# Reordering the start of the edge phase and the hand-over to the aggregation phase: earlier one-hots, later evacuation of raw transposes, and relocated column sums

A Trainium2 kernel in raw Bass, reviewed for correctness before it was run.

## The reference

~~~python
import numpy as np
import jax
import jax.numpy as jnp
def _softmax(x, axis=-1):
    return jax.nn.softmax(x, axis=axis)
def _gelu(x):
    return jax.nn.gelu(x, approximate=True)
def _silu(x):
    return jax.nn.silu(x)
def _sigmoid(x):
    return jax.nn.sigmoid(x)
def _layernorm(x, axis=-1, eps=1e-05):
    m = jnp.mean(x, axis=axis, keepdims=True)
    v = jnp.var(x, axis=axis, keepdims=True)
    return (x - m) / jnp.sqrt(v + eps)
def _scatter_add(tgt, idx, src, axis=0):
    return tgt.at[idx].add(src)
def _segment_sum(src, seg, n):
    return jax.ops.segment_sum(src, seg, n)
kernel_name = 'mk_gnn_ffn_d1_gnn_r64_52285f'
def setup_inputs(seed: int=0):
    np.random.seed(seed)
    _w = jnp.asarray
    def _rec_inputs():
        import jax
        import jax.numpy as jnp
        _gk = jax.random.key(seed)
        x = -0.000125 + 0.9999 * jax.random.normal(jax.random.fold_in(_gk, 1), (1024, 512), jnp.float32)
        src = jax.random.randint(jax.random.fold_in(_gk, 2), (16384,), 0, 1024, jnp.int32)
        dst = jax.random.randint(jax.random.fold_in(_gk, 3), (16384,), 0, 1024, jnp.int32)
        _o = jnp.argsort(dst, stable=True)
        src = src[_o]
        dst = dst[_o]
        edge_weight = jax.random.uniform(jax.random.fold_in(_gk, 12), (16384,), jnp.float32, 0.0, 0.999998)
        return (x, src, dst, edge_weight)
    x, src, dst, edge_weight = _rec_inputs()
    def _L0_gnn_setup():
        import jax, jax.numpy as jnp
        import numpy as np
        N_NODES = 1024
        key = jax.random.key(seed)
        k1, k2, k3, k4, k5 = jax.random.split(key, 5)
        in_dim, out_dim, n_edges = (512, 512, 8192)
        H = jax.random.normal(k1, (N_NODES, in_dim), dtype=jnp.float32)
        stdv = 1.0 / np.sqrt(out_dim)
        W = jax.random.uniform(k2, (in_dim, out_dim), minval=-stdv, maxval=stdv, dtype=jnp.float32)
        bias = jnp.zeros((out_dim,), dtype=jnp.float32)
        edge_row = jax.random.randint(k3, (n_edges,), 0, N_NODES, dtype=jnp.int32)
        edge_col = jax.random.randint(k4, (n_edges,), 0, N_NODES, dtype=jnp.int32)
        edge_val = jax.random.uniform(k5, (n_edges,), dtype=jnp.float32)
        return {'H': H, 'W': W, 'bias': bias, 'edge_row': edge_row, 'edge_col': edge_col, 'edge_val': edge_val}
    _L0_gnn_all = _L0_gnn_setup()
    _L0_gnn_in = {k: v for k, v in _L0_gnn_all.items() if k in ('W', 'bias')}
    del _L0_gnn_all
    def _L0_ffn_setup():
        import jax, jax.numpy as jnp
        import numpy as np
        B, S, D = (1, 64, 512)
        E, K, H = (64, 2, 256)
        HS = 32
        EPS = 1e-05
        key = jax.random.key(seed)
        ks = jax.random.split(key, 16)
        n = lambda k, shp, s=0.02: jax.random.normal(k, shp, dtype=jnp.float32) * s
        return {'x': jax.random.normal(ks[0], (B, S, D), dtype=jnp.float32), 'Wg': n(ks[1], (E, D)), 'bg': n(ks[2], (E,)), 'gamma': 1.0 + n(ks[3], (E, D)), 'beta': n(ks[4], (E, D)), 'W1': n(ks[5], (E, D, H)), 'b1': n(ks[6], (E, H)), 'W3': n(ks[7], (E, D, H)), 'b3': n(ks[8], (E, H)), 'W2': n(ks[9], (E, H, D)), 'b2': n(ks[10], (E, D)), 'gs': 1.0 + n(ks[11], (D,)), 'bs': n(ks[11], (D,)), 'Ws1': n(ks[12], (D, HS)), 'bs1': n(ks[12], (HS,)), 'Ws3': n(ks[13], (D, HS)), 'bs3': n(ks[13], (HS,)), 'Ws2': n(ks[14], (HS, D)), 'bs2': n(ks[15], (D,))}
    _L0_ffn_all = _L0_ffn_setup()
    _L0_ffn_in = {k: v for k, v in _L0_ffn_all.items() if k in ('Wg', 'bg', 'gamma', 'beta', 'W1', 'b1', 'W3', 'b3', 'W2', 'b2', 'gs', 'bs', 'Ws1', 'bs1', 'Ws3', 'bs3', 'Ws2', 'bs2')}
    del _L0_ffn_all
    return {'x': x, 'src': src, 'dst': dst, 'edge_weight': edge_weight, 'L0_gnn_W': _L0_gnn_in['W'], 'L0_gnn_bias': _L0_gnn_in['bias'], 'L0_ffn_Wg': _L0_ffn_in['Wg'], 'L0_ffn_bg': _L0_ffn_in['bg'], 'L0_ffn_gamma': _L0_ffn_in['gamma'], 'L0_ffn_beta': _L0_ffn_in['beta'], 'L0_ffn_W1': _L0_ffn_in['W1'], 'L0_ffn_b1': _L0_ffn_in['b1'], 'L0_ffn_W3': _L0_ffn_in['W3'], 'L0_ffn_b3': _L0_ffn_in['b3'], 'L0_ffn_W2': _L0_ffn_in['W2'], 'L0_ffn_b2': _L0_ffn_in['b2'], 'L0_ffn_gs': _L0_ffn_in['gs'], 'L0_ffn_bs': _L0_ffn_in['bs'], 'L0_ffn_Ws1': _L0_ffn_in['Ws1'], 'L0_ffn_bs1': _L0_ffn_in['bs1'], 'L0_ffn_Ws3': _L0_ffn_in['Ws3'], 'L0_ffn_bs3': _L0_ffn_in['bs3'], 'L0_ffn_Ws2': _L0_ffn_in['Ws2'], 'L0_ffn_bs2': _L0_ffn_in['bs2']}
def reference(x, src, dst, edge_weight, L0_gnn_W, L0_gnn_bias, L0_ffn_Wg, L0_ffn_bg, L0_ffn_gamma, L0_ffn_beta, L0_ffn_W1, L0_ffn_b1, L0_ffn_W3, L0_ffn_b3, L0_ffn_W2, L0_ffn_b2, L0_ffn_gs, L0_ffn_bs, L0_ffn_Ws1, L0_ffn_bs1, L0_ffn_Ws3, L0_ffn_bs3, L0_ffn_Ws2, L0_ffn_bs2):
    import jax
    import jax.numpy as jnp
    def _L0_gnn_ref(H, W, bias, edge_row, edge_col, edge_val):
        import jax, jax.numpy as jnp
        import numpy as np
        N_NODES = 1024
        HW = H @ W
        msgs = edge_val[:, None] * HW[edge_col]
        out = jax.ops.segment_sum(msgs, edge_row, num_segments=N_NODES)
        out = out + bias
        return jax.nn.relu(out)
    def _L0_ffn_ref(x, Wg, bg, gamma, beta, W1, b1, W3, b3, W2, b2, gs, bs, Ws1, bs1, Ws3, bs3, Ws2, bs2):
        import jax, jax.numpy as jnp
        import numpy as np
        B, S, D = (1, 64, 512)
        E, K, H = (64, 2, 256)
        HS = 32
        EPS = 1e-05
        shape = x.shape
        xt = x.reshape(-1, D)
        T = xt.shape[0]
        scores = jax.nn.sigmoid(xt @ Wg.T + bg)
        w, idx = jax.lax.top_k(scores, K)
        w = w / w.sum(-1, keepdims=True)
        cw = jnp.zeros((T, E), xt.dtype).at[jnp.arange(T)[:, None], idx].add(w)
        mu = xt.mean(-1, keepdims=True)
        var = ((xt - mu) ** 2).mean(-1, keepdims=True)
        nx = (xt - mu) * jax.lax.rsqrt(var + EPS)
        W1p = gamma[:, :, None] * W1
        b1p = b1 + jnp.einsum('ed,edh->eh', beta, W1)
        W3p = gamma[:, :, None] * W3
        b3p = b3 + jnp.einsum('ed,edh->eh', beta, W3)
        h1 = jnp.einsum('td,edh->eth', nx, W1p) + b1p[:, None, :]
        h3 = jnp.einsum('td,edh->eth', nx, W3p) + b3p[:, None, :]
        h = jax.nn.silu(h1) * h3
        hw = h * cw.T[:, :, None]
        y = jnp.einsum('eth,ehd->td', hw, W2) + cw @ b2
        nxs = nx * gs + bs
        hs = jax.nn.silu(nxs @ Ws1 + bs1) * (nxs @ Ws3 + bs3)
        z = hs @ Ws2 + bs2
        return (y + z).reshape(shape)
    x = x + _L0_gnn_ref(_layernorm(x, axis=-1), L0_gnn_W, L0_gnn_bias, src, dst, edge_weight)
    x = x + _L0_ffn_ref(_layernorm(x, axis=-1)[None], L0_ffn_Wg, L0_ffn_bg, L0_ffn_gamma, L0_ffn_beta, L0_ffn_W1, L0_ffn_b1, L0_ffn_W3, L0_ffn_b3, L0_ffn_W2, L0_ffn_b2, L0_ffn_gs, L0_ffn_bs, L0_ffn_Ws1, L0_ffn_bs1, L0_ffn_Ws3, L0_ffn_bs3, L0_ffn_Ws2, L0_ffn_bs2)[0]
    return x
_drawn_inputs = setup_inputs
def setup_inputs(seed=0):
    import zlib
    import numpy as np
    out = dict(_drawn_inputs(seed))
    spreads = {'L0_gnn_bias': (0.0, 0.1)}
    factors = {'L0_ffn_Wg': 2.8,
     'L0_ffn_bg': 8.0,
     'L0_ffn_gamma': 8.0,
     'L0_ffn_beta': 8.0,
     'L0_ffn_W1': 3.243,
     'L0_ffn_b1': 8.0,
     'L0_ffn_W3': 3.181,
     'L0_ffn_b3': 8.0,
     'L0_ffn_W2': 3.184,
     'L0_ffn_b2': 5.57,
     'L0_ffn_gs': 8.0,
     'L0_ffn_bs': 8.0,
     'L0_ffn_Ws1': 6.345,
     'L0_ffn_bs1': 8.0,
     'L0_ffn_Ws3': 6.176,
     'L0_ffn_bs3': 8.0,
     'L0_ffn_Ws2': 6.207,
     'L0_ffn_bs2': 3.941}
    for name, (base, spread) in spreads.items():
        noise = np.random.default_rng([zlib.crc32(name.encode()), seed]).standard_normal(out[name].shape)
        drawn = base * np.exp(spread * noise) if base else spread * noise
        out[name] = jnp.asarray(drawn.astype(out[name].dtype))
    for name, factor in factors.items():
        out[name] = (out[name] * factor).astype(out[name].dtype)
    return out
~~~

## The kernel before

This version passed the check below.

Parts that the change does not touch are left out, as marked.

~~~python
import numpy as np
import concourse.bass as bass
from concourse import mybir
from contextlib import ExitStack
N, D = 1024, 512
EDGES = 16384
EXPERTS, HID, HS = 64, 256, 32
EPS = 1e-5
P = 128
NB = N // P
DC = D // P
HC = HID // P
TILES = EDGES // P
WIN = 16
QUAD = 4
QUADS = TILES // QUAD
SPAN = 48
TW, QW = WIN * 8, SPAN * 8
TOP = (N + WIN) * 8 - QW
POOL_M = 1
CAP = 80
ROUNDS = -(-N // CAP)
LIST = ROUNDS * CAP
REC = 4
RING = 8
GROUPS = EXPERTS // RING
XG, AHEAD = 8, 6
YS = 4
NOWHERE = 60000.0
def moe_gnn(nc, x, src, dst, ew, W, bias, Wg, bg, gamma, beta, W1, b1, W3, b3, W2, b2,
            gs, bs, Ws1, bs1, Ws3, bs3, Ws2, bs2, out):
    f32, i32, u32, bf16 = mybir.dt.float32, mybir.dt.int32, mybir.dt.uint32, mybir.dt.bfloat16
    ALU = mybir.AluOpType
    ACT = mybir.ActivationFunctionType
    AX = mybir.AxisListType.X
    ds = bass.ds
    ctx = ExitStack()
    with ctx:
        def sb(name, shape, dt=f32):
            return ctx.enter_context(nc.sbuf_tensor(name, shape, dt))
        def sem(name):
            return ctx.enter_context(nc.semaphore(name))
        nx_rows = nc.dram_tensor("nx_rows", (N, D), f32).ap()
        slots = nc.dram_tensor("slots", (EXPERTS * LIST, REC), f32).ap()
        y_rows = nc.dram_tensor("y_rows", (2 * N, D), f32).ap()
        w13 = sb("w13", [P, RING, 2, DC, HID])
        w2 = sb("w2", [P, RING, HC, D])
        X = sb("X", [P, NB, D])
        A = sb("A", [P, (N + WIN) * 8])
        HW = sb("HW", [P, NB, D])
        GW = sb("GW", [P, DC, D])
        osl = sb("osl", [P, 2, 8, P])
        M = sb("M", [P, 2, QUAD, P])
        xh = sb("xh", [P, 2, D])
        xhT = sb("xhT", [P, 2, DC, P])
        AT = sb("AT", [P, 2, NB, P])
# ... lines 57 to 74 left out
        R = sb("R", [P, DC, P])
# ... lines 76 to 108 left out
        C = GW[:, 1, 128:192]
# ... lines 110 to 128 left out
        L = late[0:EXPERTS, o:o + CAP * REC]
        o += CAP * REC
        TOK = late[0:CAP, o:o + 64].bitcast(i32)
        DROW = late[0:CAP, o + 64:o + 128].bitcast(i32)
        CW = late[0:CAP, o + 128:o + 192]
# ... lines 134 to 155 left out
        bank = [ctx.enter_context(nc.psum_tensor(f"bank{i}", [P, 512], f32)) for i in range(8)]
        route_bank = [bank[7]] * (NB - 1) + [bank[0]]
        z_bank = [bank[i] for i in (2, 3, 4, 2, 4, 3, 5, 7)]
        edges_in, gw_in, raw_in, small_in, ws_in = (sem(s) for s in (
            "edges_in", "gw_in", "raw_in", "small_in", "ws_in"))
        x_in = [sem(f"x_in{i}") for i in range(4)]
        late_in = sem("late_in")
        consts = sem("consts")
        sentinel_out = sem("sentinel_out")
        dve_chain = sem("dve_chain")
        act_chain = sem("act_chain")
        pool_chain = sem("pool_chain")
        edge_prepped = sem("edge_prepped")
        edges_transposed = sem("edges_transposed")
        edges_ready = sem("edges_ready")
        base_ready, base_ps = sem("base_ready"), sem("base_ps")
        rounds_ready = sem("rounds_ready")
        raw_transposed = sem("raw_transposed")
        raw_evac = sem("raw_evac")
        wsb_ready = sem("wsb_ready")
        sums_done = sem("sums_done")
        stats_ready = sem("stats_ready")
        rstd_ready = sem("rstd_ready")
        xh_ready = sem("xh_ready")
        xhT_ps = sem("xhT_ps")
        xhT_ready = sem("xhT_ready")
        hw_ps = sem("hw_ps")
        hw_ready = sem("hw_ready")
        key_copied, osl_chain, m_pool = sem("key_copied"), sem("osl_chain"), sem("m_pool")
        osl_ready = sem("osl_ready")
        m_ready = sem("m_ready")
        quad_done = [sem("first_quad_done"), sem("second_quad_done")]
        a_chain = sem("a_chain")
        win_chain = sem("win_chain")
        at_ps = sem("at_ps")
# ... lines 191 to 215 left out
        held = sem("held")
        def hold(engine):
            engine.sem_inc(held, 1)
        W1v = W1.rearrange("e (p c) h -> e p (c h)", c=DC)
# ... lines 220 to 223 left out
        def _(sp):
# ... lines 225 to 235 left out
            sp.dma_start(gs4[:, 1, :], bs.rearrange("(p c) -> p c", c=DC)).then_inc(small_in, 16)
            sp.dma_start(bc[:, 0:64], bg.partition_broadcast(P)).then_inc(small_in, 16)
            sp.dma_start(bc[:, 64:96], bs1.partition_broadcast(P)).then_inc(small_in, 16)
            sp.dma_start(bc[:, 96:128], bs3.partition_broadcast(P)).then_inc(small_in, 16)
            sp.dma_start(Ws[:, :, 0:32], Ws1.rearrange("(p c) n -> p c n", c=DC)).then_inc(ws_in, 16)
            sp.dma_start(Ws[:, :, 32:64], Ws3.rearrange("(p c) n -> p c n", c=DC)).then_inc(ws_in, 16)
# ... lines 242 to 250 left out
            for u in range(RING):
                load_expert(u, u)
            sp.wait_ge(edges_ready, 3)
            sp.dma_start(biasB, bias.partition_broadcast(P)).then_inc(late_in, 16)
            sp.dma_start(stackB[0:64, :], b2).then_inc(late_in, 16)
# ... lines 256 to 290 left out
        def _(pool):
            g = nc.gpsimd
            g.memset(ones[:, :], 1.0).then_inc(consts, 1)
            pool.wait_ge(consts, 1)
            g.affine_select(out=ident[:, :], in_=ones[:, :], pattern=[[-1, P]], compare_op=ALU.is_equal,
# ... lines 296 to 309 left out
            pool_n = [0]
            def link(ins):
                pool_n[0] += 1
                ins.then_inc(pool_chain, 1)
# ... lines 314 to 319 left out
            inverse_deviations(range(0, 2), 1)
            pool.wait_ge(edges_ready, 1)
            R1 = pool.value_load(rounds_sb[0:1, 0:1], min_val=1, max_val=N // WIN)
            def pair(r, j, first):
                half = (r * (NB // 2) + j) * 4
                for h in range(4):
                    if not first or h >= 2:
                        pool.wait_ge(m_pool, (half + (h - 1)) * 2)
                        hold(pool)
                    g.tensor_copy(key8[h % 2], eT[:, 0, ds(j * 32 + 8 * h, 8)]).then_inc(key_copied, 1)
                    g.tensor_copy(w8[h % 2], eT[:, 2, ds(j * 32 + 8 * h, 8)]).then_inc(key_copied, 1)
                    pool.wait_ge(key_copied, (half + (h + 1)) * 2)
                    for q in (2 * h, 2 * h + 1):
                        if not first or q >= 4:
                            pool.wait_ge(quad_done[q % 2], half + (q // 2 - 1))
                        elif q == 2:
                            pool.wait_ge(raw_transposed, 2)
                        hold(pool)
                        for k in range(POOL_M):
# ... lines 339 to 345 left out
            pool.wait_ge(ws_in, 32)
            pool.wait_ge(raw_transposed, 2)
            for c in range(DC):
                g.tensor_scalar(R[:, c, 64:128], Ws[:, c, :], gs4[:, 0, c:c + 1], None, ALU.mult)
                ins = g.tensor_scalar(Wsb[:, c, :], Ws[:, c, :], gs4[:, 1, c:c + 1], None, ALU.mult)
            ins.then_inc(wsb_ready, 1)
            with pool.Fori(1, NB // 2) as j:
                pair(0, j, False)
# ... lines 354 to 359 left out
            def scatter_records(s):
# ... lines 361 to 363 left out
                for k in range(2):
                    g.indirect_dma_start(slots, bass.IndirectOffsetOnAxis(ap=slot[:, s, k:k + 1], axis=0),
                                         rec[:, s, k, :], None).then_inc(rec_out[s % 2], 16)
            pool.wait_ge(edges_ready, 3)
            link(g.affine_select(out=before, in_=ones[:, :], pattern=[[1, P]], compare_op=ALU.is_gt,
                                 fill=0.0, base=0, channel_multiplier=-1))
# ... lines 370 to 392 left out
            def scatter(u, count):
                pool.wait_ge(y_ready, count)
                hold(pool)
                g.indirect_dma_start(y_rows, bass.IndirectOffsetOnAxis(ap=idx_s[:, u:u + 1], axis=0), ysb[u % YS], None,
                                     bounds_check=2 * N - 1, oob_is_err=False).then_inc(y_out[u % YS], 16)
            with pool.Fori(0, R2) as r:
                pool.wait_ge(list_ready, r + 1)
                hold(pool)
                g.tensor_copy(idx_g[:, 0:AHEAD], TOK[:, 0:AHEAD]).then_inc(idx_copied, 1)
                pool.wait_ge(idx_copied, r * (2 * GROUPS + 1) + 1)
                hold(pool)
                for u in range(AHEAD):
                    gather(u, u)
                def group(gi, first, last):
                    n = RING if last else RING + AHEAD
                    base = r * EXPERTS + gi * RING
                    for b in range(AHEAD):
                        pool.wait_ge(xg_in[b], (r * GROUPS + gi + 1) * 16)
                    hold(pool)
                    g.tensor_copy(idx_g[:, 0:n], TOK[:, ds(gi * RING, n)]).then_inc(idx_copied, 1)
                    if not first:
                        for b in range(YS):
                            pool.wait_ge(y_out[b], (r * (EXPERTS // YS) + gi * (RING // YS)) * 16)
                        hold(pool)
                    g.tensor_copy(idx_s[:, :], DROW[:, ds(gi * RING, RING)]).then_inc(idx_copied, 1)
                    pool.wait_ge(idx_copied, r * (2 * GROUPS + 1) + gi * 2 + 3)
                    hold(pool)
                    for u in range(RING):
                        if not (last and u >= RING - AHEAD):
                            if not first or u + AHEAD >= XG:
                                pool.wait_ge(xe_ps, base + (u + AHEAD - XG + 1))
                                hold(pool)
                            gather(u + AHEAD, (u + AHEAD) % XG)
                        if u:
                            scatter(u - 1, base + u)
                    scatter(RING - 1, base + RING)
                group(0, True, False)
                with pool.Fori(1, GROUPS - 1) as gi:
                    group(gi, False, False)
                group(GROUPS - 1, False, True)
                for b in range(YS):
                    pool.wait_ge(y_out[b], (r + 1) * (16 * EXPERTS // YS))
        @block.scalar
        def _(act):
            a = nc.scalar
            a.memzero(A[:, :]).then_inc(a_chain, 4)
            act.wait_ge(raw_transposed, 1)
            a.copy(R[:, :, 0:64], bank[2][:, 0:256].rearrange("p (c e) -> p c e", c=DC)).then_inc(raw_evac, 1)
            a.copy(gT[:, :, :].rearrange("p c e -> p (c e)"), bank[2][:, 256:512]).then_inc(raw_evac, 1)
            act.wait_ge(raw_transposed, 2)
            a.copy(bT[:, :, :].rearrange("p c e -> p (c e)"), bank[3][:, 0:256]).then_inc(raw_evac, 1)
            a.copy(b13T[:, :, :, :].rearrange("p a m e -> p (a m e)"), bank[3][:, 256:512]).then_inc(raw_evac, 1)
            act.wait_ge(edges_ready, 1)
            R1 = act.value_load(rounds_sb[0:1, 0:1], min_val=1, max_val=N // WIN)
            def one_hots(half, j, h, first):
                if not first or h >= 2:
                    act.wait_ge(quad_done[1], half + (h - 1))
                for k in range(8):
                    ins = a.activation(osl[:, h % 2, k, :], iota[:, :], ACT.Abs, bias=eT[:, 1, ds(j * 32 + 8 * h + k, 1)])
                ins.then_inc(osl_chain, 1)
                act.wait_ge(osl_chain, half + (h + 1))
                a.activation(osl[:, h % 2, :, :], osl[:, h % 2, :, :], ACT.Relu, scale=-1.0, bias=1.0).then_inc(osl_ready, 1)
            def x_transposed(g, u):
                act.wait_ge(xhT_ps, g + 1)
                a.copy(xhT[:, u, :, :].rearrange("p c n -> p (c n)"), bank[4 + u][:, :]).then_inc(xhT_ready, 1)
            def x_times_w(g, u):
                act.wait_ge(hw_ps, g + 1)
                act.wait_ge(sentinel_out, 16)
                a.copy(HW[:, ds(g, 1), :].rearrange("p a n -> p (a n)"), bank[6 + u][:, :]).then_inc(hw_ready, 1)
            def pair(j, last):
                half = j * 4
                x_transposed(j * 2, 0)
                one_hots(half, j, 2, False)
                one_hots(half, j, 3, False)
                x_times_w(j * 2, 0)
                x_transposed(j * 2 + 1, 1)
                if not last:
                    one_hots(half + 4, j + 1, 0, False)
                    one_hots(half + 4, j + 1, 1, False)
                    x_times_w(j * 2 + 1, 1)
            one_hots(0, 0, 0, True)
            one_hots(0, 0, 1, True)
            with act.Fori(0, NB // 2 - 1) as j:
                pair(j, False)
            pair(NB // 2 - 1, True)
            act.wait_ge(wsb_ready, 1)
            x_times_w(NB - 1, 1)
            with act.If(R1 > 1):
                with act.Fori(1, R1) as r:
                    with act.Fori(0, NB // 2) as j:
                        for h in range(4):
                            one_hots((r * (NB // 2) + j) * 4, j, h, False)
            def copy_a(s):
                if s >= 2:
                    act.wait_ge(out_ps, s - 1)
                for k in range(2):
                    act.wait_ge(at_ps, 2 * s + k + 1)
                    a.copy(AT[:, s % 2, 4 * k:4 * k + 4, :].rearrange("p k n -> p (k n)"),
                           bank[2 * (s % 2) + k][:, :]).then_inc(at_ready, 1)
            copy_a(0)
            for s in range(NB + 2):
# ... lines 494 to 498 left out
                if 1 <= s <= NB:
# ... lines 500 to 506 left out
                    if t >= 2:
                        act.wait_ge(route_ps, t - 1)
                    a.copy(nxT[t % 2].rearrange("p c n -> p (c n)"), bank[6][:, :]).then_inc(nxT_ready, 1)
            act.wait_ge(tokens_ready, 1)
            R2 = act.value_load(rounds_sb[0:1, 1:2], min_val=1, max_val=ROUNDS)
            with act.Fori(0, R2) as r:
                def group(g, first):
# ... lines 514 to 536 left out
        def _(dve):
            v = nc.vector
            chain = [0]
            def link(ins):
                chain[0] += 1
                ins.then_inc(dve_chain, 1)
# ... lines 543 to 563 left out
            mark(v.tensor_reduce(mn, d8, AX, ALU.min))
            mark(v.tensor_reduce(mx, d8, AX, ALU.max))
            need(c_hi)
            mark(v.tensor_tensor(key, d8, shi, ALU.add))
            need(c_lo)
            v.tensor_scalar(slof, slo, -1.0, None, ALU.mult).then_inc(edge_prepped, 1)
            mean_and_variance(range(0, 2))
            dve.wait_ge(edges_transposed, 1)
            by_quad = lambda a: a.rearrange("a (q k) -> a q k", k=QUAD)
            of_quad = lambda a: a.unsqueeze(2).broadcast_to([1, QUADS, QUAD])
            mn_row, mx_row = lohi[:, 0, :], lohi[:, 1, :]
            c_row = mark(v.tensor_copy(lohi.rearrange("a b t -> a (b t)"), bank[1][0:1, 0:2 * P]))
            mark(v.tensor_copy(eT[:, :, :].rearrange("p a t -> p (a t)"), bank[0][:, 0:3 * P]))
            need(c_row)
            c_min = mark(v.tensor_reduce(quad_min, by_quad(mn_row), AX, ALU.min))
            c_max = mark(v.tensor_reduce(quad_max, by_quad(mx_row), AX, ALU.max))
            c_spr = mark(v.tensor_tensor(spread_row, mx_row, mn_row, ALU.subtract))
            need(c_min)
            c_over = mark(v.tensor_tensor(by_quad(over_row), by_quad(mn_row), of_quad(quad_min), ALU.subtract))
            need(c_max)
            c_sum = mark(v.tensor_tensor(quad_max, quad_max, quad_min, ALU.subtract))
            need(c_spr)
            c_s = mark(v.tensor_reduce(spread, spread_row, AX, ALU.max))
            need(c_over)
            c_o = mark(v.tensor_reduce(over_most, over_row, AX, ALU.max))
            need(c_sum)
            mark(v.tensor_reduce(reach, quad_max, AX, ALU.max))
            need(c_s, c_o)
            link(v.tensor_scalar(general, spread, float(TW), None, ALU.is_ge))
            link(v.scalar_tensor_tensor(general, over_most, float(QW - TW), general, ALU.is_gt, ALU.max))
            v.scalar_tensor_tensor(neg_base, over_row, general, mn_row, ALU.mult, ALU.subtract).then_inc(base_ready, 1)
            c_at = mark(v.tensor_scalar(quad_at, quad_min, float(TOP), None, ALU.min))
            c_re = mark(v.tensor_tensor(reach_i, reach, general, ALU.mult))
            need(c_at)
            dve.wait_ge(base_ready, 1)
            c_t = mark(v.scalar_tensor_tensor(by_quad(sum_row), by_quad(neg_base), -1.0, of_quad(quad_at), ALU.mult, ALU.subtract))
            need(c_re)
            link(v.tensor_scalar(reach_i, reach_i, 7, None, ALU.arith_shift_right))
            mark(v.tensor_scalar(rounds_sb[0:1, 0:1], reach_i, 1.0, None, ALU.add))
            link(v.tensor_scalar(tile_at, sum_row, float(QW - TW), None, ALU.min))
            dve.wait_ge(base_ps, 1)
            v.tensor_tensor(eT[:, 0, :], eT[:, 0, :], bank[1][:, 384:512], ALU.add).then_inc(edges_ready, 1)
            dve.wait_ge(edges_ready, 1)
            R1 = dve.value_load(rounds_sb[0:1, 0:1], min_val=1, max_val=N // WIN)
            BEHIND = 3
            def sums(r, j, q):
                done = dve.snap((r * (NB // 2) + j) * 4)
                at = dve.value_load(quad_at[0:1, ds(j * 8 + q, 1)], min_val=0, max_val=TOP)
                to = A[:, ds(at, QW)]
                dve.wait_ge(quad_done[q % 2], done + (q // 2 + 1))
                dve.wait_ge(a_chain, done * 2 + (q + 4))
                v.tensor_tensor(to, to, bank[q % 4][:, 0:QW], ALU.add).then_inc(a_chain, 1)
            def sum_pair(r, j, with_x, first):
                for q in range(8):
                    if with_x and q < 2:
                        b = j * 2 + q
                        if first or q == 0:
                            dve.wait_ge(rstd_ready, 1 if first else 2)
                        v.tensor_scalar(xh[:, q, :], X[:, ds(b, 1), :].rearrange("p a n -> p (a n)"),
                                        mv[:, ds(b, 1), 0], rstd[:, ds(b, 1)],
                                        ALU.subtract, ALU.mult).then_inc(xh_ready, 1)
                    if first and q == 2:
                        dve.wait_ge(raw_transposed, 2)
                    for k in range(POOL_M, QUAD):
                        t = j * 32 + (QUAD * q + k)
                        ins = v.tensor_scalar(Mq[q % 4][:, k, :], iota[:, :], eT[:, 0, ds(t, 1)], eT[:, 2, ds(t, 1)],
                                              ALU.is_equal, ALU.mult)
                    ins.then_inc(m_ready, 1)
                    if with_x and first and q == 1:
                        mean_and_variance(range(2, NB))
                    if q >= BEHIND:
                        sums(r, j, q - BEHIND)
                    elif not first:
                        sums(r, j - 1, q - BEHIND + 8)
            def all_pairs(r, with_x):
# ... lines 639 to 643 left out
            all_pairs(0, True)
            more = dve.snap(R1)
            with dve.If(more > 1):
                with dve.Fori(1, R1) as r:
                    w = dve.snap(r * 6)
                    v.tensor_scalar(eT[:, 0, :], eT[:, 0, :], float(P), None, ALU.subtract).then_inc(win_chain, 1)
                    v.tensor_scalar(neg_base, neg_base, float(TW), None, ALU.subtract).then_inc(win_chain, 1)
                    v.tensor_scalar(quad_min, quad_min, float(TW), None, ALU.add).then_inc(win_chain, 1)
                    dve.wait_ge(win_chain, w - 3)
                    v.tensor_scalar(quad_at, quad_min, float(TOP), None, ALU.min).then_inc(win_chain, 1)
                    dve.wait_ge(win_chain, w - 2)
                    v.scalar_tensor_tensor(by_quad(sum_row), by_quad(neg_base), -1.0, of_quad(quad_at),
                                           ALU.mult, ALU.subtract).then_inc(win_chain, 1)
                    dve.wait_ge(win_chain, w - 1)
                    v.tensor_scalar(tile_at, sum_row, float(QW - TW), None, ALU.min).then_inc(win_chain, 1)
                    dve.wait_ge(win_chain, w)
                    hold(dve)
                    all_pairs(r, False)
            dve.wait_ge(a_chain, R1 * QUADS + 4)
            dve.wait_ge(hw_ps, NB)
            dve.wait_ge(sums_done, 1)
            link(v.tensor_tensor(bc[:, 64:128], bc[:, 64:128], bank[4][:, 0:64], ALU.add))
            v.memset(C, 0.0).then_inc(edges_ready, 1)
            dve.wait_ge(edges_ready, 2)
            for i in range(2):
                ins = v.memset(stack[i][:, 96:97], 1.0)
            ins.then_inc(edges_ready, 1)
            def relu_add(s):
                dve.wait_ge(out_ps, s + 1)
                if s == 0:
                    dve.wait_ge(late_in, 64)
                link(v.tensor_tensor(tmp, bank[4 + s % 2][:, :], biasB, ALU.add))
                v.scalar_tensor_tensor(X[:, s, :], tmp, 0.0, X[:, s, :], ALU.max, ALU.add).then_inc(x1_ready, 1)
                dve.wait_ge(x1_ready, s + 1)
                link(v.bn_stats(st6, X[:, s, :]))
                v.bn_aggr(mv1[:, s, :], st6).then_inc(mv1_ready, 1)
            def route(t):
# ... lines 681 to 683 left out
                dve.wait_ge(ratio_ready, t + 1)
                mark(v.tensor_tensor(vr[:, 64:128], route_bank[t][:, 64:128], bc[:, 64:128], ALU.add))
                link(v.scalar_tensor_tensor(vr[:, 0:64], route_bank[t][:, 0:64], ratio[:, t:t + 1], bc[:, 0:64], ALU.mult, ALU.add))
                v.tensor_scalar(er, vr[:, 0:96], -87.0, None, ALU.max).then_inc(vr_ready, 1)
                dve.wait_ge(er_ready, t + 1)
                link(v.tensor_scalar(er, er, 1.0, None, ALU.add))
                link(v.reciprocal(sg, er))
                c_m8 = mark(v.max(m8, sg[:, 0:64]))
                c_hs = mark(v.tensor_tensor(hsig, vr[:, 64:96], sg[:, 64:96], ALU.mult))
                need(c_m8)
                c_i8 = mark(v.max_index(i8, m8, sg[:, 0:64]))
                c_ss = mark(v.tensor_tensor(ssum, m8[:, 0:1], m8[:, 1:2], ALU.add))
                need(c_hs, c_i8)
                c_id = mark(v.tensor_copy(idf[i], i8[:, 0:2]))
# ... lines 698 to 704 left out
                need(c_oh)
                mark(v.tensor_tensor(Mk[i], oh[i][:, 0, :], oh[i][:, 1, :], ALU.add))
                need(c_cw)
                link(v.tensor_scalar(weighted, oh[i][:, 0, :], rec[:, t, 0, 2:3], None, ALU.mult))
                v.scalar_tensor_tensor(stack[i][:, 0:64], oh[i][:, 1, :], rec[:, t, 1, 2:3], weighted,
                                       ALU.mult, ALU.add).then_inc(stack_ready, 1)
            def rank(t):
                i = t % 2
# ... lines 713 to 719 left out
                need(c_pos)
                v.scalar_tensor_tensor(slot[:, t, :], idf[i], float(LIST), pos, ALU.mult, ALU.add).then_inc(rec_ready, 1)
            def add_shared(t):
                dve.wait_ge(z_ps, t + 1)
                v.tensor_tensor(X[:, t, :], X[:, t, :], z_bank[t][:, :], ALU.add).then_inc(z_added, 1)
            for s in range(1, NB + 2):
                if s <= NB:
# ... lines 727 to 736 left out
            link(v.tensor_reduce(nround, over, AX, ALU.add))
            v.tensor_copy(rounds_sb[0:1, 1:2], nround).then_inc(tokens_ready, 1)
            dve.wait_ge(tokens_ready, 1)
            R2 = dve.value_load(rounds_sb[0:1, 1:2], min_val=1, max_val=ROUNDS)
            with dve.Fori(0, R2) as r:
# ... lines 742 to 760 left out
                def group(gi, last):
                    base = r * EXPERTS + gi * RING
                    for u in range(RING):
                        if not (last and u == RING - 1):
                            rows(gi, u + 1, base + u + 2)
                        dve.wait_ge(sl_ready, base + u + 1)
                        for m in range(HC):
                            ins = v.scalar_tensor_tensor(hT[u % 2][:, m, :], bank[4 + u % 2][:, m * CAP:(m + 1) * CAP],
                                                         b13T[:, 1, m, ds(gi * RING + u, 1)], sl[u % 2][:, m, :],
                                                         ALU.add, ALU.mult)
                        ins.then_inc(hT_ready, 1)
                with dve.Fori(0, GROUPS - 1) as gi:
# ... lines 773 to 776 left out
            for s in range(NB):
                dve.wait_ge(fin_in[s], 16)
                link(v.tensor_tensor(X[:, s, :], X[:, s, :], yfin[:, s, 0, :], ALU.add))
                v.tensor_tensor(X[:, s, :], X[:, s, :], yfin[:, s, 1, :], ALU.add).then_inc(fin_ready, 1)
        @block.tensor
        def _(pe):
# ... lines 783 to 789 left out
            t.matmul(bank[1][0:1, P:2 * P], mx, ident[:, :], start=True, stop=True).then_inc(edges_transposed, 1)
            pe.wait_ge(base_ready, 1)
            t.matmul(bank[1][:, 384:512], ones[0:1, :], neg_base, start=True, stop=True).then_inc(base_ps, 1)
            pe.wait_ge(raw_in, 80)
            id64 = ident[0:64, 0:64]
            for i, raw in enumerate((raw_wg, raw_g, raw_b)):
                flat = raw.rearrange("e c d -> e (c d)")
                for c in range(DC):
                    ins = t.transpose(bank[2 + i // 2][:, (i % 2) * 256 + 64 * c:(i % 2) * 256 + 64 * c + 64],
                                      flat[:, c:c + DC * (P - 1) + 1:DC], id64)
                if i == 1:
                    ins.then_inc(raw_transposed, 1)
            for c in range(2 * HC):
                ins = t.transpose(bank[3][:, 256 + 64 * c:320 + 64 * c], raw_b13[:, c, :], id64)
            ins.then_inc(raw_transposed, 1)
            pe.wait_ge(raw_evac, 4)
            pe.wait_ge(edges_ready, 1)
            R1 = pe.value_load(rounds_sb[0:1, 0:1], min_val=1, max_val=N // WIN)
            def pair(r, j, with_x):
                half = pe.snap((r * (NB // 2) + j) * 4)
                quad = pe.snap(half * 2)
                for u in range(2):
                    if with_x:
                        pe.wait_ge(xh_ready, j * 2 + u + 1)
                        for c in range(DC):
                            ins = t.transpose(bank[4 + u][:, c * P:(c + 1) * P], xh[:, u, c:c + DC * (P - 1) + 1:DC], ident[:, :])
                        ins.then_inc(xhT_ps, 1)
                    for q in range(4 * u, 4 * u + 4):
                        if q % 2 == 0:
                            pe.wait_ge(osl_ready, half + (q // 2 + 1))
                        _, at = nc.values_load_multi_w_load_instructions(
                            tile_at[0:1, ds(j * 32 + QUAD * q, QUAD)], engines=[mybir.EngineType.PE],
                            min_val=0, max_val=QW - TW, skip_runtime_bounds_check_because="DVE bounded them by min, and a tile's window starts after its quad's")
                        pe.wait_ge(m_pool, quad + (q + 1))
                        pe.wait_ge(m_ready, quad + (q + 1))
                        pe.wait_ge(a_chain, quad + (q + 1))
                        t.matmul(bank[q % 4][:, 0:QW], ones[0:1, 0:P // 2].bitcast(bf16),
                                 zeros[0:1, :].unsqueeze(1).broadcast_to([1, QW // 64, 64]), start=True, stop=False)
                        for k in range(QUAD):
                            ins = t.matmul(bank[q % 4][:, ds(at[k], TW)], osl[:, (q // 2) % 2, (q % 2) * QUAD + k, :],
                                           Mq[q % 4][:, k, :], start=False, stop=(k == QUAD - 1))
                        ins.then_inc(quad_done[q % 2], 1)
                    if with_x:
                        pe.wait_ge(gw_in, 16)
                        pe.wait_ge(xhT_ready, j * 2 + u + 1)
                        for c in range(DC):
                            ins = t.matmul(bank[6 + u][:, :], xhT[:, u, c, :], GW[:, c, :], start=(c == 0), stop=(c == DC - 1))
                        ins.then_inc(hw_ps, 1)
            with pe.Fori(0, NB // 2) as j:
                pair(0, j, True)
            with pe.If(R1 > 1):
                with pe.Fori(1, R1) as r:
                    pe.wait_ge(win_chain, r * 6)
                    hold(pe)
                    with pe.Fori(0, NB // 2) as j:
                        pair(r, j, False)
            pe.wait_ge(wsb_ready, 1)
            for c in range(DC):
                ins = t.matmul(bank[4][:, 0:64], ones[:, :], Wsb[:, c, :], start=(c == 0), stop=(c == DC - 1))
            ins.then_inc(sums_done, 1)
            pe.wait_ge(edges_ready, 3)
            pe.wait_ge(hw_ready, NB)
            A3 = A[:, :].rearrange("p (n s) -> p n s", s=8)
            def transpose_a(s):
                for k in range(NB):
                    ins = t.transpose(bank[2 * (s % 2) + k // 4][:, (k % 4) * P:(k % 4 + 1) * P], A3[:, k * P:(k + 1) * P, s], ident[:, :])
                    if k % 4 == 3:
                        ins.then_inc(at_ps, 1)
            def sum_messages(s, ks):
                if ks[0] == 0:
                    pe.wait_ge(at_ready, 2 * s + 2)
                    if s >= 2:
                        pe.wait_ge(x1_ready, s - 1)
                for k in ks:
                    ins = t.matmul(bank[4 + s % 2][:, :], AT[:, s % 2, k, :], HW[:, k, :], start=(k == 0), stop=(k == NB - 1))
                if ks[-1] == NB - 1:
                    ins.then_inc(out_ps, 1)
            def transpose_nx(b):
                pe.wait_ge(nx_ready, b + 1)
                if b >= 1:
                    pe.wait_ge(nxT_ready, b)
                for c in range(DC):
                    ins = t.transpose(bank[6][:, c * P:(c + 1) * P], nx[b % 2][:, c:c + DC * (P - 1) + 1:DC], ident[:, :])
                ins.then_inc(nxT_ps, 1)
            def route(b):
                pe.wait_ge(nxT_ready, b + 1)
                if 1 <= b < NB - 1:
                    pe.wait_ge(rec_ready, b)
                for c in range(DC):
                    ins = t.matmul(route_bank[b][:, 0:P], nxT[b % 2][:, c, :], R[:, c, :], start=(c == 0), stop=(c == DC - 1))
                ins.then_inc(route_ps, 1)
            def rank(b):
                pe.wait_ge(stack_ready, b + 1)
                t.transpose(bank[7][0:97, 0:P], stack[b % 2], ident[:, :])
                t.matmul(bank[7][:, 128:192], before, Mk[b % 2], start=True, stop=False)
                if b >= 1:
                    pe.wait_ge(rec_ready, b)
                ins = t.matmul(bank[7][:, 128:192], ones[:, :], C, start=False, stop=True)
                if b == NB - 1:
                    t.matmul(bank[7][0:1, 256:320], ones[:, 0:1], Mk[b % 2], start=True, stop=False)
                    ins = t.matmul(bank[7][0:1, 256:320], ones[:, 0:1], C, start=False, stop=True)
                ins.then_inc(rank_ps, 1)
            def shared(b):
                pe.wait_ge(stackT_ready, b + 1)
                if b == 2:
                    pe.wait_ge(x1_ready, NB)
                if 3 <= b < 6:
                    pe.wait_ge(z_added, (1, 3, 2)[b - 3])
                if b == NB - 1:
                    pe.wait_ge(tokens_ready, 1)
                t.matmul(z_bank[b][:, :], stackT[b], stackB, start=True, stop=True).then_inc(z_ps, 1)
            transpose_a(0)
            for s in range(NB):
                if s + 1 < NB:
                    transpose_a(s + 1)
                if s >= 2:
                    sum_messages(s, range(0, 2))
                    route(s - 2)
                    sum_messages(s, range(2, 8))
                else:
                    sum_messages(s, range(0, 8))
                if s >= 1:
                    transpose_nx(s - 1)
                if s >= 2:
                    rank(s - 2)
# ... lines 915 to 922 left out
            pe.wait_ge(tokens_ready, 1)
            R2 = pe.value_load(rounds_sb[0:1, 1:2], min_val=1, max_val=ROUNDS)
            with pe.Fori(0, R2) as r:
                pe.wait_ge(list_in, (r + 1) * 16)
                hold(pe)
                for a in range(3):
                    ins = t.transpose(bank[6][0:CAP, 64 * a:64 * a + 64], L[:, a:a + REC * (CAP - 1) + 1:REC], ident[0:64, 0:64])
# ... lines 930 to 973 left out
_INS = ['x', 'src', 'dst', 'edge_weight', 'L0_gnn_W', 'L0_gnn_bias', 'L0_ffn_Wg', 'L0_ffn_bg', 'L0_ffn_gamma',
        'L0_ffn_beta', 'L0_ffn_W1', 'L0_ffn_b1', 'L0_ffn_W3', 'L0_ffn_b3', 'L0_ffn_W2', 'L0_ffn_b2', 'L0_ffn_gs',
        'L0_ffn_bs', 'L0_ffn_Ws1', 'L0_ffn_bs1', 'L0_ffn_Ws3', 'L0_ffn_bs3', 'L0_ffn_Ws2', 'L0_ffn_bs2']
def kernel(**inputs):
# ... lines 978 to 983 left out
    for name in _INS:
        a = _np.ascontiguousarray(inputs[name])
        arrays[f"in_{name}_dram"] = a
        args.append(nc.dram_tensor(f"in_{name}_dram", a.shape, _mybir.dt.from_np(a.dtype), kind="ExternalInput").ap())
    out = nc.dram_tensor("out_dram", (N, D), _mybir.dt.float32, kind="ExternalOutput").ap()
# ... lines 989 to 992 left out
~~~

## The change

The change shortens two waits on the critical path. ScalarE builds its first one-hot batch as soon as the transposed edge data is in `eT`, under a new semaphore `slo_ready`. It evacuates the raw weight transposes afterwards, and TensorE waits for that only where it reuses bank 2. At the end of the edge phase TensorE begins transposing `A` once `a_chain` is complete. The `Wsb` column sums move behind the first transposes and into bank 7, so the wait for `edges_ready` 3 moves to `route(0)`.

~~~diff
--- before.py
+++ after.py
@@ -167,9 +167,9 @@
         pool_chain = sem("pool_chain")
         edge_prepped = sem("edge_prepped")
         edges_transposed = sem("edges_transposed")
         edges_ready = sem("edges_ready")
-        base_ready, base_ps = sem("base_ready"), sem("base_ps")
+        slo_ready, base_ready, base_ps = sem("slo_ready"), sem("base_ready"), sem("base_ps")
         rounds_ready = sem("rounds_ready")
         raw_transposed = sem("raw_transposed")
         raw_evac = sem("raw_evac")
         wsb_ready = sem("wsb_ready")
@@ -435,16 +435,8 @@
         @block.scalar
         def _(act):
             a = nc.scalar
             a.memzero(A[:, :]).then_inc(a_chain, 4)
-            act.wait_ge(raw_transposed, 1)
-            a.copy(R[:, :, 0:64], bank[2][:, 0:256].rearrange("p (c e) -> p c e", c=DC)).then_inc(raw_evac, 1)
-            a.copy(gT[:, :, :].rearrange("p c e -> p (c e)"), bank[2][:, 256:512]).then_inc(raw_evac, 1)
-            act.wait_ge(raw_transposed, 2)
-            a.copy(bT[:, :, :].rearrange("p c e -> p (c e)"), bank[3][:, 0:256]).then_inc(raw_evac, 1)
-            a.copy(b13T[:, :, :, :].rearrange("p a m e -> p (a m e)"), bank[3][:, 256:512]).then_inc(raw_evac, 1)
-            act.wait_ge(edges_ready, 1)
-            R1 = act.value_load(rounds_sb[0:1, 0:1], min_val=1, max_val=N // WIN)
             def one_hots(half, j, h, first):
                 if not first or h >= 2:
                     act.wait_ge(quad_done[1], half + (h - 1))
                 for k in range(8):
@@ -469,10 +461,19 @@
                 if not last:
                     one_hots(half + 4, j + 1, 0, False)
                     one_hots(half + 4, j + 1, 1, False)
                     x_times_w(j * 2 + 1, 1)
+            act.wait_ge(slo_ready, 1)
             one_hots(0, 0, 0, True)
+            act.wait_ge(raw_transposed, 1)
+            a.copy(R[:, :, 0:64], bank[2][:, 0:256].rearrange("p (c e) -> p c e", c=DC)).then_inc(raw_evac, 1)
+            a.copy(gT[:, :, :].rearrange("p c e -> p (c e)"), bank[2][:, 256:512]).then_inc(raw_evac, 1)
+            act.wait_ge(raw_transposed, 2)
+            a.copy(bT[:, :, :].rearrange("p c e -> p (c e)"), bank[3][:, 0:256]).then_inc(raw_evac, 1)
+            a.copy(b13T[:, :, :, :].rearrange("p a m e -> p (a m e)"), bank[3][:, 256:512]).then_inc(raw_evac, 1)
             one_hots(0, 0, 1, True)
+            act.wait_ge(edges_ready, 1)
+            R1 = act.value_load(rounds_sb[0:1, 0:1], min_val=1, max_val=N // WIN)
             with act.Fori(0, NB // 2 - 1) as j:
                 pair(j, False)
             pair(NB // 2 - 1, True)
             act.wait_ge(wsb_ready, 1)
@@ -572,9 +573,9 @@
             by_quad = lambda a: a.rearrange("a (q k) -> a q k", k=QUAD)
             of_quad = lambda a: a.unsqueeze(2).broadcast_to([1, QUADS, QUAD])
             mn_row, mx_row = lohi[:, 0, :], lohi[:, 1, :]
             c_row = mark(v.tensor_copy(lohi.rearrange("a b t -> a (b t)"), bank[1][0:1, 0:2 * P]))
-            mark(v.tensor_copy(eT[:, :, :].rearrange("p a t -> p (a t)"), bank[0][:, 0:3 * P]))
+            v.tensor_copy(eT[:, :, :].rearrange("p a t -> p (a t)"), bank[0][:, 0:3 * P]).then_inc(slo_ready, 1)
             need(c_row)
             c_min = mark(v.tensor_reduce(quad_min, by_quad(mn_row), AX, ALU.min))
             c_max = mark(v.tensor_reduce(quad_max, by_quad(mx_row), AX, ALU.max))
             c_spr = mark(v.tensor_tensor(spread_row, mx_row, mn_row, ALU.subtract))
@@ -600,8 +601,9 @@
             need(c_re)
             link(v.tensor_scalar(reach_i, reach_i, 7, None, ALU.arith_shift_right))
             mark(v.tensor_scalar(rounds_sb[0:1, 0:1], reach_i, 1.0, None, ALU.add))
             link(v.tensor_scalar(tile_at, sum_row, float(QW - TW), None, ALU.min))
+            dve.wait_ge(slo_ready, 1)
             dve.wait_ge(base_ps, 1)
             v.tensor_tensor(eT[:, 0, :], eT[:, 0, :], bank[1][:, 384:512], ALU.add).then_inc(edges_ready, 1)
             dve.wait_ge(edges_ready, 1)
             R1 = dve.value_load(rounds_sb[0:1, 0:1], min_val=1, max_val=N // WIN)
@@ -661,9 +663,9 @@
                     all_pairs(r, False)
             dve.wait_ge(a_chain, R1 * QUADS + 4)
             dve.wait_ge(hw_ps, NB)
             dve.wait_ge(sums_done, 1)
-            link(v.tensor_tensor(bc[:, 64:128], bc[:, 64:128], bank[4][:, 0:64], ALU.add))
+            link(v.tensor_tensor(bc[:, 64:128], bc[:, 64:128], bank[7][:, 0:64], ALU.add))
             v.memset(C, 0.0).then_inc(edges_ready, 1)
             dve.wait_ge(edges_ready, 2)
             for i in range(2):
                 ins = v.memset(stack[i][:, 96:97], 1.0)
@@ -801,9 +803,8 @@
                     ins.then_inc(raw_transposed, 1)
             for c in range(2 * HC):
                 ins = t.transpose(bank[3][:, 256 + 64 * c:320 + 64 * c], raw_b13[:, c, :], id64)
             ins.then_inc(raw_transposed, 1)
-            pe.wait_ge(raw_evac, 4)
             pe.wait_ge(edges_ready, 1)
             R1 = pe.value_load(rounds_sb[0:1, 0:1], min_val=1, max_val=N // WIN)
             def pair(r, j, with_x):
                 half = pe.snap((r * (NB // 2) + j) * 4)
@@ -822,8 +823,10 @@
                             min_val=0, max_val=QW - TW, skip_runtime_bounds_check_because="DVE bounded them by min, and a tile's window starts after its quad's")
                         pe.wait_ge(m_pool, quad + (q + 1))
                         pe.wait_ge(m_ready, quad + (q + 1))
                         pe.wait_ge(a_chain, quad + (q + 1))
+                        if q == 2:
+                            pe.wait_ge(raw_evac, 4)
                         t.matmul(bank[q % 4][:, 0:QW], ones[0:1, 0:P // 2].bitcast(bf16),
                                  zeros[0:1, :].unsqueeze(1).broadcast_to([1, QW // 64, 64]), start=True, stop=False)
                         for k in range(QUAD):
                             ins = t.matmul(bank[q % 4][:, ds(at[k], TW)], osl[:, (q // 2) % 2, (q % 2) * QUAD + k, :],
@@ -842,14 +845,10 @@
                     pe.wait_ge(win_chain, r * 6)
                     hold(pe)
                     with pe.Fori(0, NB // 2) as j:
                         pair(r, j, False)
-            pe.wait_ge(wsb_ready, 1)
-            for c in range(DC):
-                ins = t.matmul(bank[4][:, 0:64], ones[:, :], Wsb[:, c, :], start=(c == 0), stop=(c == DC - 1))
-            ins.then_inc(sums_done, 1)
-            pe.wait_ge(edges_ready, 3)
-            pe.wait_ge(hw_ready, NB)
+            pe.wait_ge(a_chain, R1 * QUADS + 4)
+            hold(pe)
             A3 = A[:, :].rearrange("p (n s) -> p n s", s=8)
             def transpose_a(s):
                 for k in range(NB):
                     ins = t.transpose(bank[2 * (s % 2) + k // 4][:, (k % 4) * P:(k % 4 + 1) * P], A3[:, k * P:(k + 1) * P, s], ident[:, :])
@@ -860,8 +859,10 @@
                     pe.wait_ge(at_ready, 2 * s + 2)
                     if s >= 2:
                         pe.wait_ge(x1_ready, s - 1)
                 for k in ks:
+                    if s == 0 and k == NB - 1:
+                        pe.wait_ge(hw_ready, NB)
                     ins = t.matmul(bank[4 + s % 2][:, :], AT[:, s % 2, k, :], HW[:, k, :], start=(k == 0), stop=(k == NB - 1))
                 if ks[-1] == NB - 1:
                     ins.then_inc(out_ps, 1)
             def transpose_nx(b):
@@ -872,9 +873,11 @@
                     ins = t.transpose(bank[6][:, c * P:(c + 1) * P], nx[b % 2][:, c:c + DC * (P - 1) + 1:DC], ident[:, :])
                 ins.then_inc(nxT_ps, 1)
             def route(b):
                 pe.wait_ge(nxT_ready, b + 1)
-                if 1 <= b < NB - 1:
+                if b == 0:
+                    pe.wait_ge(edges_ready, 3)
+                elif b < NB - 1:
                     pe.wait_ge(rec_ready, b)
                 for c in range(DC):
                     ins = t.matmul(route_bank[b][:, 0:P], nxT[b % 2][:, c, :], R[:, c, :], start=(c == 0), stop=(c == DC - 1))
                 ins.then_inc(route_ps, 1)
@@ -898,8 +901,13 @@
                 if b == NB - 1:
                     pe.wait_ge(tokens_ready, 1)
                 t.matmul(z_bank[b][:, :], stackT[b], stackB, start=True, stop=True).then_inc(z_ps, 1)
             transpose_a(0)
+            pe.wait_ge(wsb_ready, 1)
+            pe.wait_ge(hw_ready, NB)
+            for c in range(DC):
+                ins = t.matmul(bank[7][:, 0:64], ones[:, :], Wsb[:, c, :], start=(c == 0), stop=(c == DC - 1))
+            ins.then_inc(sums_done, 1)
             for s in range(NB):
                 if s + 1 < NB:
                     transpose_a(s + 1)
                 if s >= 2:
~~~

## The check

The check is the build for the chip, then a run in the instruction-level simulator with its race detector on. The run must end, and the outputs must be finite and agree with the reference within bounds. The ways it can end:

A. it passes
B. a data race: two accesses to the same memory (SBUF, PSUM or DRAM) that nothing orders, a PSUM bank conflict among them
C. a semaphore race: a wait that different increments can meet, or an increment or clear that is not ordered with a wait and can change what the wait sees
D. deadlock or hang: instructions wait on each other for ever, whether the build finds the cycle, the simulator stops, or the run times out
E. NaN or inf turns up in an output or on the way
F. wrong values: finite, but they differ from the reference by more than the check allows
G. a read of memory that was never written or still holds another tile's data, or an access out of bounds
H. the build refuses the kernel: no space, an operand or instruction that the hardware rules do not allow, or a check of the builder such as low-precision accumulation
I. the chip stops the program with an error

## The review, before the run

**`eT` and `slo_ready`.** DVE copies bank 0 into `eT` and increments `slo_ready`. ACT waits for 1 and reads only `eT[:, 1, ...]`. The later DVE add rewrites only `eT[:, 0, :]`, so the byte ranges are disjoint.

The copy no longer advances `dve_chain`. Its result was unnamed, so no visible `need` refers to it, and `dve.wait_ge(slo_ready, 1)` now guards the add. Pool and DVE read `eT` after `edges_ready` 1, which follows that wait.

**`iota` for the early one-hots.** `slo_ready` follows `edges_transposed`. The waits that ACT formerly inherited beyond that point are, besides DVE's own `dve_chain` waits, `base_ready`, `base_ps` and `raw_in`. None of them concerns the Pool constants, so whatever ordered `iota` before still does.

**Banks 2 and 3.** ACT reads the raw transposes from them. Quads 0 and 1 write banks 0 and 1, whose DVE readers finish before `edges_ready` 1. Quad 2 is the first to write bank 2, and it waits `raw_evac` 4. Quad 3 comes later in PE order. ACT makes exactly four increments, and later trips find the value still 4.

**Progress at the start.** `one_hots(0,0,0,True)` waits only on its own `osl_chain`. PE's raw transposes need DVE and DMA, not ACT. Quad 0 needs `osl_ready` 1. Quad 2 needs `osl_ready` 2 and `raw_evac` 4, both produced before ACT waits on any quad. There is no cycle.

**`A` before `transpose_a(0)`.** `a_chain` receives 4 from the memzero and 32 per round. PE waits for `R1 * QUADS + 4`, which is 36 for one round and equals the full total. All DVE writes of `A` and all DVE reads of banks 0–3 are then complete.

**Banks 4 and 5.** They were last read by ACT's `xhT` copies. PE has already waited `xhT_ready` 8, and the sums no longer occupy bank 4.

**Bank 7.** ACT drains `x_times_w(7,1)` and raises `hw_ready` to 8. PE waits for that before the sums. DVE reads `bank[7][:, 0:64]` after `sums_done`, and its later increments take `edges_ready` to 3. The next PE write to the bank is `route(0)`, which waits `edges_ready` 3. `transpose_nx` uses bank 6, also free at `hw_ready` 8.

**`HW`.** `hw_ready` 8 precedes every `sum_messages`, so the extra wait at `k == NB - 1` is redundant but harmless.

**`C`, `stack`, `before`.** `rank(0)` follows `route(0)`, so PE still sees the `C` memset. DVE writes `C` only after `hw_ps` 8 and `sums_done`.

**Progress at the end.** The sums need `wsb_ready` and `hw_ready` 8, neither of which depends on `edges_ready` 3. `sums_done` releases DVE, then SP's late loads and `relu_add`. Past its wait on the `a_chain` total, PE's first demand on DVE comes after the sums. No cycle appears.

**Least trusted place.** `Wsb` is now read after `transpose_a(0)` has raised `at_ps`. `copy_a(0)` may therefore write `AT[:, 0]` while the sums run. The definition of `Wsb` is not shown.

Pool waits `raw_transposed` 2 before writing `Wsb`, which hints that it shares storage with the raw buffers. The `raw_transposed` waits at `q == 2` hint that some of those lie under `Mq[2]` or `Mq[3]`, possibly inside `AT`. In the first half of `AT` this would be a race. In the second half it is ordered, because `copy_a(1)` needs `at_ps` 3, which PE raises after the sums. Sums placed exactly between the two transposes fit the safe layout, but no visible line proves it.

A smaller doubt of the same kind is scratch under `osl`, which ACT now writes before `edges_ready` 1.

**Numerics.** The arithmetic is unchanged, and the sums use the same operands and columns in another bank.

Chances: A 0.67, B 0.24, C 0.02, D 0.02, E 0.01, F 0.02, G 0.01, H 0.01, I 0.00.

Forecast: A

## The result

The version passed the check.

## Which parts matter

Each of these was run through the same check:

- the change without its part at lines 846 to 864 (from `pe.wait_ge(wsb_ready, 1)`) of the kernel before: failed with a data race ("PsumBankConflict: PSUM bank conflict (core 0): DVE READ(bank7) and the earlier Activation READ(bank7) both use PSUM bank 7, partitions 0-31, and nothing orders them: the earlier instruction is Activation instruction #165 and engine DVE is only synchronized with Activation instructions through #164. Two engines may not access one 2048-byte PSUM bank within the same 32-partition quadrant at the same time, reads included and whether or not their bytes overlap (here partitions 0-127 on Activation and 0-127 on DVE): the bank is one single-ported RAM per parti")

## Why

The version holds because every wait the change removes is replaced by one placed before the first access that needs it.

**Bank 7, the new home of the column sums.** In the edge phase ACT reads bank 7 in `x_times_w`, last of all in `x_times_w(NB - 1, 1)`. PE now waits `pe.wait_ge(hw_ready, NB)` before the sums. That increment comes from the ACT copy itself, so PE's write follows ACT's read. DVE reads `bank[7][:, 0:64]` after `sums_done`, so it follows ACT's read through PE.

The run with a part left out bears on this place, though it is a mixed kernel. There the old sums into bank 4 stay, ahead of the new ones in bank 7, and they raise `sums_done` before PE waits for `hw_ready` to reach `NB`. So DVE reads bank 7 before the new sums are in it. DVE's wait `dve.wait_ge(hw_ps, NB)` says that PE has filled bank 7, not that ACT has emptied it. The tool reports "DVE READ(bank7) and the earlier Activation READ(bank7)" with nothing to order them.

The tool does not name the ACT line, but the code leaves one candidate. The earlier bank 7 copy, for block 5, precedes `x_transposed(7, 1)` in ACT order. PE waits for that transpose's `xhT_ready` 8 before it fills bank 7 for the eighth `hw_ps`. Only the copy for block 7 stays unordered. Two reads suffice for the fault: the Trainium skill's PSUM page counts reads against reads as collisions.

**Bank 7 afterwards.** The next PE write is `route(0)`. It waits `edges_ready` 3, which DVE raises after its bank 7 read. The order also exists without that line: `sum_messages(2, ...)` earlier in PE order waits `x1_ready` 1, and `relu_add(0)` raises it after the same DVE read.

**Bank 4.** `sum_messages(0, ...)` writes it before any wait on `edges_ready` 3. Had the column sums stayed in bank 4, DVE's read of them would have had no order against that write. This slip was not run.

**`A` and banks 0 to 3.** PE's last wait on `a_chain` in round 0 is for 24 + 8 = 32, while the full count is 4 + 32 = 36. Up to four DVE sums can still be open. `pe.wait_ge(a_chain, R1 * QUADS + 4)` closes them before `transpose_a(0)`. Formerly `edges_ready` 3 covered this. Removing only the new wait was not run.

**Banks 2 and 3.** `if q == 2: pe.wait_ge(raw_evac, 4)` precedes the first reuse of bank 2, and quad 3 follows in PE order. ACT makes four increments, before it waits on any quad. Quad 2 also waits `osl_ready` 2 ahead of it, which ACT raises in `one_hots(0, 0, 1, True)`, after the four copies in ACT order, so the copies are covered by that wait too. A version without the `raw_evac` wait was not run.

**`eT`.** ACT reads `eT[:, 1, ...]` after `slo_ready`. DVE's later add writes `eT[:, 0, :]`, a different range, and waits `slo_ready` itself.

**Shared storage.** The definitions of `Wsb` and `osl`'s neighbours are not shown. `copy_a(0)` can run beside the sums, so an overlap of `Wsb` with `AT[:, 0]` would have left two unordered accesses. The clean run under the race detector speaks against that and against scratch under the early `osl` writes.

The runs do not settle whether each added wait is needed by itself, or whether the change saves time.

## On a chip

No chip run is shown, so the intended gain in time is open. The Trainium skill's PSUM page says that overlapping accesses by two engines to one bank and quadrant raise an error on hardware, and the orders that prevent this here rest on semaphores in the code. The path with `R1 > 1` may be untried.

## The review in hindsight

The forecast was right. The step that the run with a part left out bears on is in the bank 7 paragraph: ACT drains `x_times_w(7,1)`, raises `hw_ready` to 8, and "PE waits for that before the sums". The run without the part at lines 846 to 864, in which the old sums raise `sums_done` ahead of any wait for `hw_ready` 8, failed on this bank, between ACT's read and DVE's read.

The weight of doubt lay elsewhere. The review called `Wsb` under `AT` the least trusted place and put 0.24 on a data race, while bank 7 was closed in a few lines. The `Wsb` doubt was reasonable, since the definition is left out above, and the review correctly separated the unordered half `AT[:, 0]` from the half ordered by `at_ps` 3. The clean run answers it.

The bank 7 paragraph names the PE wait but does not say why DVE's own `hw_ps` wait would not have been enough. It also leaves out that `x1_ready` already orders `route(0)` after DVE's read, so the `edges_ready` 3 wait is not the only guard. Neither point affects the forecast.

## What to carry to other kernels

When a result moves to another PSUM bank, list the bank's last reader on every engine and follow a semaphore chain from that read to the new write and to the new read. A semaphore that says the bank was filled does not say it was emptied. Two reads of one bank and quadrant by different engines need an order as well, as the run with the part left out shows. When a wait moves later, list everything it used to cover, and find a replacement for each item before its first use.
